# A change to a kernel

A Trainium2 kernel in raw Bass. Each change is traced through the code before it is run; then its result is given, and at the end why.

## The inputs

From the reference program:

~~~python
kernel_name = 'mk_decoder_postln_d2_seqx_r8_5cd9e2'
~~~

The reference program's inputs, by name, type and shape:

~~~text
x: float32 [32, 64, 128]
ctx_1024: float32 [32, 64, 128]
L0_attn_ln1_g: float32 [128]
L0_attn_ln1_b: float32 [128]
L0_attn_ln2_g: float32 [128]
L0_attn_ln2_b: float32 [128]
L0_attn_W1: float32 [128, 512]
L0_attn_b1: float32 [512]
L0_attn_W2: float32 [512, 128]
L0_attn_b2: float32 [128]
L0_xattn_Wq: float32 [128, 128]
L0_xattn_bq: float32 [128]
L0_xattn_Wk: float32 [128, 128]
L0_xattn_bk: float32 [128]
L0_xattn_Wv: float32 [128, 128]
L0_xattn_bv: float32 [128]
L0_xattn_Wo: float32 [128, 128]
L0_xattn_bo: float32 [128]
L0_ffn_wg: float32 [128, 8]
L0_ffn_w1: float32 [8, 128, 512]
L0_ffn_b1: float32 [8, 512]
L0_ffn_w2: float32 [8, 512, 128]
L0_ffn_b2: float32 [8, 128]
L1_attn_W_write: float32 [128, 128]
L1_attn_W_read: float32 [128, 128]
L1_attn_decay: float32 []
L1_attn_log_alpha: float32 []
L1_xattn_w: float32 [128]
L1_xattn_u: float32 [128]
L1_ffn_attention_mask: float32 [4, 1, 512, 512]
L1_ffn_position_ids: int32 [4, 512]
L1_ffn_router_w: float32 [128, 1]
L1_ffn_router_b: float32 [1]
L1_ffn_wq: float32 [128, 128]
L1_ffn_wk: float32 [128, 128]
L1_ffn_wv: float32 [128, 128]
L1_ffn_wo: float32 [128, 128]
L1_ffn_w1: float32 [128, 512]
L1_ffn_w2: float32 [512, 128]
L1_ffn_ln1: float32 [128]
L1_ffn_ln2: float32 [128]
~~~

## The kernel

This version passes the check below. Parts that the changes do not touch are left out, as marked.

~~~python
from contextlib import ExitStack
import numpy as np
import concourse.bass as bass
from concourse import mybir
F32 = mybir.dt.float32
BF16 = mybir.dt.bfloat16
I32 = mybir.dt.int32
ALU = mybir.AluOpType
ACT = mybir.ActivationFunctionType
AX = mybir.AxisListType.X
B, S, D = 32, 64, 128
T = B * S
P = 128
NT = T // P
NQ = NT // 4
H, HD = 16, 8
F = 512
FC = F // P
E, TOPK = 8, 2
CAP = TOPK * ((T + E - 1) // E)
LN_EPS = 1e-5
RMS_EPS = 1e-6
NEG = -1e30
KEEP = int(0.125 * S)
NSEL = KEEP - 1
BPS = P // KEEP
NS = B // BPS
BT = NT // NS
VW = 2 * (HD + 1)
def constants():
# ... lines 31 to 36 left out
    W = 16
    ok = (k[None] <= pos[:, None]) & (k[None] >= pos[:, None] - (W - 1)) & (k[None] <= 2 * pos[:, None] - (W - 1))
    c["window"] = np.where(ok, 0.0, NEG)
    npad = np.where(pos < W - 1, np.minimum(pos + 1, W - 1 - pos), 0)
# ... lines 41 to 51 left out
    c["row_index"] = np.tile(p[None, :], (P, 1))
    c["decay_steps"] = np.maximum(p[None, :] - 1 - p[:, None], 0)
    c["causal"] = same & (p[None, :] > p[:, None]) & (pos[:, None] > 0)
    c["steps"] = np.tile(np.maximum(k - 1.0, 0.0)[None], (P, 8))
    c["carry"] = np.tile((k > 0)[None], (P, 8))
    c["first_choice"] = np.tile(E - np.arange(E)[None], (P, 1))
    c["expert_base"] = np.tile((CAP * np.arange(E))[None], (P, 1))
# ... lines 59 to 62 left out
    c["inv_freq"] = np.tile((1.0 / np.float32(10000.0) ** (np.arange(0, HD, 2, dtype=np.float32) / np.float32(HD)))[None], (P, 1))
    c["scan_carry"] = np.tile((np.arange(2 * NT) > 0)[None], (P, E))
    at, cols = {}, []
# ... lines 66 to 68 left out
        at[name] = (n, a.shape[1])
# ... lines 70 to 72 left out
CONST_AT, CONST = constants()
def build(nc, io):
    with ExitStack() as ctx:
        def sb(name, shape, dt=F32):
            return ctx.enter_context(nc.sbuf_tensor(name, [P] + shape, dt))
        def sem(name):
            return ctx.enter_context(nc.semaphore(name))
        x_tok = sb("x_tok", [NT, D])
        x_side = sb("x_side", [NT, D])
        work = sb("work", [NT, D])
# ... lines 83 to 87 left out
        v_pair = sb("v_pair", [B, H // 2, VW])
        k_heads = sb("k_heads", [2, 2, 8, S])
        probs = sb("probs", [2, H * S])
        probsT = sb("probsT", [2, H * S])
        neg_max = sb("neg_max", [2, H])
        neg_max0 = sb("neg_max0", [4, H])
        pad_exp = sb("pad_exp", [4, H])
        denom = sb("denom", [2, H])
        r_denom = sb("r_denom", [2, H])
        stats = sb("stats", [NT, 6])
        mv = sb("mv", [NT, 2])
        var_e = sb("var_e", [NT, 1])
        rstd = sb("rstd", [NT, 1])
        neg_half = sb("neg_half", [NT])
        con = sb("con", [CONST.shape[1]])
        ident_bf = sb("ident_bf", [P], BF16)
# ... lines 104 to 137 left out
        ROUTE = {"onehot": 0, "logits": 256, "eq": 384, "gate": 512, "tot": 640, "run": 896, "at": 1152, "m0": 1408,
                 "m1": 1424, "c": 1440, "e": 1456, "gt": 1472, "tie": 1488, "ge": 1504}
        place = sb("place", [2, TOPK * NT], I32)
        expert_in = nc.dram_tensor("expert_in", (E * CAP + TOPK * T, D), F32, kind="Internal").ap()
        expert_out = nc.dram_tensor("expert_out", (E * CAP, D), F32, kind="Internal").ap()
        def expert_x(e):
            return q_diag[:, 2 * e:2 * e + 2].rearrange("p t g n -> p (t g) n")
        def expert_y(e):
            return probsT[:, e % 2, 0:512].rearrange("p (t d) -> p t d", d=D)
        def fetched(k, t):
            return x_side[:, t] if k == 0 else k_comp[:, t].rearrange("p g s -> p (g s)")
        def route(name, n):
            return routing[:, ROUTE[name]:ROUTE[name] + n]
        def sel(t):
            return mw1[:, t // 4, (t % 4) * P:(t % 4 + 1) * P]
        def selT(t):
            return mw1[:, 4 + t // 4, (t % 4) * P:(t % 4 + 1) * P]
        def rope_z(g, which, half):
            at = 3072 + g * 512 + which * 256 + half * P
            return hT_flat[:, at:at + P]
        def scrap(i):
            return probsT[:, :, :].rearrange("p a n -> p (a n)")[:, i * P:(i + 1) * P]
        def seqs(ap):
            return ap.rearrange("p (b s) -> p b s", s=S)
        def rec_b(q, i):
            return hT[:, q % 2, i]
        def con_at(name):
            a, n = CONST_AT[name]
            return con[:, a:a + n]
        ident = con_at("ident")
        COL = {"bq": 0, "bk": 2, "b1": 4, "u": 8, "w": 9, "ln1": 10, "ln2": 11, "router": 12, "decay": 13,
               "log_alpha": 14, "router_b": 15, "half_alpha": 16, "log_gamma": 17, "ed": 18, "eg": 19, "t": 20, "t2": 21, "t3": 22}
        def col(name, n=1):
            return cols[:, COL[name]:COL[name] + n]
        bank = ctx.enter_context(nc.psum_tensor("bank", [P, 8, 512], F32))
# ... lines 173 to 184 left out
        def names(stage, *what):
            return {n: sem(f"{stage}_{n}") for n in what}
        class Chain:
            def __init__(self, eng, s):
                self.eng, self.s, self.n = eng, s, 0
            def __call__(self, ins):
                self.n += 1
                ins.then_inc(self.s, 1)
                self.eng.wait_ge(self.s, self.n)
        def end_stage(eng, n):
            eng.drain().then_inc(stage_end, 1)
            eng.wait_ge(stage_end, 4 * n)
        ATT = ("spread", "scores", "shifted", "exp", "transposed", "evacuated", "weighted", "taken", "max", "pad")
        att = {s: names(s, *(ATT if s == "cross" else ATT[:-2])) for s in ("self", "cross", "slots")}
        LNS = ("stats", "rstd", "y", "yT", "yT_out")
        norm_sems = names("norm", *LNS)
        ln = {s: {**norm_sems, "tiles": NT * i, "quads": NQ * i}
              for i, s in enumerate(("ln1", "ln3", "ln4", "ln5", "ln6", "ln7", "ln8"))}
        ln["ln2"] = {**names("norm2", "stats", "rstd"), "tiles": 0, "quads": 0}
        s_h, s_hT, s_o, s_o_free, s_h_free = (sem(n) for n in ("ffn_h", "ffn_hT", "ffn_out", "ffn_out_free", "ffn_h_free"))
        s_mh, s_mhT, s_mo, s_mo_free, s_mh_free = (sem(n) for n in ("moe_h", "moe_hT", "moe_out", "moe_out_free", "moe_h_free"))
        s_side = sem("s_side")
        s_qkv, s_qv_free, s_k_free = sem("s_qkv"), sem("s_qv_free"), sem("s_k_free")
        s_oT, s_oTs, s_wo, s_wo_free = sem("s_oT"), sem("s_oTs"), sem("s_wo"), sem("s_wo_free")
        s_r = names("route", "logits", "chosen", "ranks", "gap", "exp", "slots")
        s_moe = names("experts", "zeroed", "placed", "turned", "xT", "out")
        s_moe_in = [sem(f"moe_in{e}") for e in range(E)]
# ... lines 212 to 217 left out
        block = ctx.enter_context(nc.Block())
        def head_view(ap):
            return ap.rearrange("p (h k) -> p h k", k=S)
        o_view = bank[:, 6, 0:H * (HD + 1)].rearrange("p (h e) -> p h e", e=HD + 1)
        def att_spread(pool, s, n):
            hm = con_at("head_of_row")[:, None, :, None].to_broadcast([P, 2, 8, S])
            for i in range(n):
                if i >= 2:
                    pool.wait_ge(s["scores"], i - 1)
                nc.gpsimd.tensor_tensor(k_heads[:, i % 2], k_comp[:, i, :, None, :].to_broadcast([P, 2, 8, S]),
                                        hm, ALU.mult).then_inc(s["spread"], 1)
        def att_pe(pe, s, n, mask_lhs, mask_of):
            def scores(i):
                pe.wait_ge(s["spread"], i + 1)
                if i >= 2:
                    pe.wait_ge(s["shifted"], i - 1)
                for g in (0, 1):
                    out = bank[:, 2 * (i % 2) + g, :]
                    nc.tensor.matmul(out, q_diag[:, i, g], k_heads[:, i % 2, g].rearrange("p h k -> p (h k)"),
                                     start=True, stop=False)
                    last = nc.tensor.matmul(out, mask_lhs, mask_of(i), start=False, stop=True)
                last.then_inc(s["scores"], 1)
            def turn(i):
                pe.wait_ge(s["exp"], i + 1)
                if i >= 1:
                    pe.wait_ge(s["evacuated"], i)
                for hp in range(H // 2):
                    last = nc.tensor.transpose(bank[:, 4 + hp // 4, (hp % 4) * P:(hp % 4 + 1) * P],
                                               probs[:, i % 2, hp * P:(hp + 1) * P], ident)
                last.then_inc(s["transposed"], 1)
            def weigh(i):
                pe.wait_ge(s["evacuated"], i + 1)
                if i >= 1:
                    pe.wait_ge(s["taken"], i)
                for b in (0, 1):
                    for hp in range(H // 2):
                        at = hp * P + b * S
                        last = nc.tensor.matmul(bank[b * S:(b + 1) * S, 6, hp * VW:(hp + 1) * VW],
                                                probsT[:, i % 2, at:at + S], v_pair[:, 2 * i + b, hp],
                                                start=True, stop=True)
                last.then_inc(s["weighted"], 1)
            for i in range(n + 2):
                if i < n:
                    scores(i)
                if 1 <= i <= n:
                    turn(i - 1)
                if i >= 2:
                    weigh(i - 2)
        def att_act(act, s, n, pad):
            def evac(i):
                act.wait_ge(s["transposed"], i + 1)
                if i >= 2:
                    act.wait_ge(s["weighted"], i - 1)
                nc.scalar.copy(probsT[:, i % 2], bank[:, 4:6, :].rearrange("p a n -> p (a n)")).then_inc(s["evacuated"], 1)
            for i in range(n):
                if i >= 1:
                    evac(i - 1)
                if pad:
                    act.wait_ge(s["max"], i + 1)
                    if i >= 4:
                        act.wait_ge(s["taken"], i - 3)
                    nc.scalar.activation(pad_exp[:, i % 4], neg_max0[:, i % 4], ACT.Exp).then_inc(s["pad"], 1)
                act.wait_ge(s["shifted"], i + 1)
                nc.scalar.activation(probs[:, i % 2], probs[:, i % 2], ACT.Exp).then_inc(s["exp"], 1)
            evac(n - 1)
        def att_dve(dve, s, n, pad, link):
            def shift(i):
                m = neg_max[:, i % 2]
                sc = bank[:, 2 * (i % 2):2 * (i % 2) + 2, :].rearrange("p a (h k) -> p (a h) k", k=S)
                dve.wait_ge(s["scores"], i + 1)
                link(nc.vector.tensor_reduce(m, sc, AX, ALU.max, negate=True))
                if pad:
                    link(nc.vector.tensor_scalar(m, m, con_at("pad_ceiling"), None, ALU.min))
                    if i >= 4:
                        dve.wait_ge(s["pad"], i - 3)
                    nc.vector.tensor_scalar(neg_max0[:, i % 4], m, 0.0, None, ALU.min).then_inc(s["max"], 1)
                if i >= 2:
                    dve.wait_ge(s["transposed"], i - 1)
                nc.vector.tensor_tensor(head_view(probs[:, i % 2]), sc, m[:, :, None].to_broadcast([P, H, S]),
                                        ALU.add).then_inc(s["shifted"], 1)
            def take(i):
                d, r = denom[:, i % 2], r_denom[:, i % 2]
                dve.wait_ge(s["weighted"], i + 1)
                if pad:
                    dve.wait_ge(s["pad"], i + 1)
                    link(nc.vector.scalar_tensor_tensor(d, pad_exp[:, i % 4], con_at("npad"), o_view[:, :, HD],
                                                        ALU.mult, ALU.add))
                    link(nc.vector.reciprocal(r, d))
                else:
                    link(nc.vector.reciprocal(r, o_view[:, :, HD]))
                nc.vector.tensor_tensor(work[:, i].rearrange("p (h d) -> p h d", d=HD), o_view[:, :, 0:HD],
                                        r[:, :, None].to_broadcast([P, H, HD]), ALU.mult).then_inc(s["taken"], 1)
            for i in range(n + 2):
                if i < n:
                    shift(i)
                if i >= 2:
                    take(i - 2)
        def ln_stats(s, t):
            def f(link):
                link(nc.vector.bn_stats(stats[:, t], work[:, t]))
                nc.vector.bn_aggr(mv[:, t], stats[:, t]).then_inc(s["stats"], 1)
            return f
        def ln_apply(dve, s, t, out):
            dve.wait_ge(s["rstd"], s["tiles"] + t + 1)
            return nc.vector.tensor_scalar(out, work[:, t], mv[:, t, 0:1], rstd[:, t], ALU.subtract, ALU.mult)
        def ln_dve(dve, s, link, head, tail, lag=2):
            for t in range(NT + lag):
                if t < NT:
                    head(t)
                    ln_stats(s, t)(link)
                if t >= lag:
                    tail(t - lag)
        def rstd_of(pool, s, t, link, eps=LN_EPS):
            pool.wait_ge(s["stats"], s["tiles"] + t + 1)
            link(nc.gpsimd.tensor_scalar(var_e[:, t], mv[:, t, 1:2], eps, None, ALU.add))
            nc.gpsimd.tensor_tensor(rstd[:, t], var_e[:, t], neg_half[:, t:t + 1], ALU.pow).then_inc(s["rstd"], 1)
        def ln_pool(pool, s, link, eps=LN_EPS):
            for t in range(NT):
                rstd_of(pool, s, t, link, eps)
        def ln_pe(pe, s, quad, src):
            bk = 6 + quad % 2
            if s["quads"] + quad >= 2:
                pe.wait_ge(s["yT_out"], s["quads"] + quad - 1)
            for j in range(4):
                t = 4 * quad + j
                pe.wait_ge(s["y"], s["tiles"] + t + 1)
                last = nc.tensor.transpose(bank[:, bk, j * P:(j + 1) * P], src[:, t], ident)
            last.then_inc(s["yT"], 1)
        def ln_act(act, s, quad):
            act.wait_ge(s["yT"], s["quads"] + quad + 1)
            nc.scalar.copy(xT[:, quad * 512:(quad + 1) * 512], bank[:, 6 + quad % 2, :]).then_inc(s["yT_out"], 1)
        LOADS = ((rows[:, :, :], "rows"), (cols[:, 0:16], "cols"), (aw1[:, :], "L0_attn_W1"),
# ... lines 350 to 354 left out
        N_W = len(LOADS)
        @block.sync
        def _(sp):
            sp.dma_start(con[:, :], io["const"]).then_inc(s_con, 16)
            sp.dma_start(k_comp[:, :, :, :], io["k_self"]).then_inc(s_attn_in, 16)
            sp.dma_start(q_diag[:, :, :, :], io["q_self"]).then_inc(s_attn_in, 16)
            sp.dma_start(v_pair[:, :, :, :], io["v_self"]).then_inc(s_attn_in, 16)
            sp.dma_start(x_tok[:, :, :], io["x"]).then_inc(s_x, 16)
            for dst, src in LOADS:
                sp.dma_start(dst, io[src]).then_inc(s_w, 16)
            sp.wait_ge(s_setup, 3)
            sp.dma_start(expert_in[0:E * CAP, :].rearrange("(n p) d -> p n d", p=P),
                         hT[:, 0, 0, None, 0:D].to_broadcast([P, E * CAP // P, D])).then_inc(s_moe["zeroed"], 16)
            sp.wait_ge(s_w, 16 * N_W)
            sp.wait_ge(s_x, 16)
# ... lines 370 to 376 left out
            for q in range(NQ):
                sp.wait_ge(ln["ln8"]["y"], ln["ln8"]["tiles"] + 4 * q + 4)
                sp.dma_start(io["out"][:, 4 * q:4 * q + 4], x_tok[:, 4 * q:4 * q + 4]).then_inc(s_out, 16)
            sp.wait_ge(s_out, 16 * NQ)
            sp.wait_ge(stage_end, 4)
        @block.gpsimd
        def _(pool):
# ... lines 384 to 386 left out
            link(nc.gpsimd.memset(hT[:, 0, 0, 0:D], 0.0))
            nc.gpsimd.memset(xT0[:, 0:1], 0.0).then_inc(s_setup, 1)
            pool.wait_ge(s_con, 16)
            pool.wait_ge(s_attn_in, 48)
            att_spread(pool, att["self"], NT)
            ln_pool(pool, ln["ln1"], link)
            for q in range(NQ):
                side = x_side[:, 4 * q:4 * q + 4]
                pool.wait_ge(ln["ln1"]["yT"], q + 1)
                tt(side, side, rows[:, 4:5].to_broadcast([P, 4, D]), ALU.add).then_inc(s_side, 1)
            for t in range(NT + 2):
                if t < NT:
                    rstd_of(pool, ln["ln2"], t, link)
                if t >= 2:
                    rstd_of(pool, ln["ln3"], t - 2, link)
            for q in range(NQ):
                pool.wait_ge(ln["ln3"]["y"], ln["ln3"]["tiles"] + 4 * q + 4)
                tt(x_side[:, 4 * q:4 * q + 4], x_tok[:, 4 * q:4 * q + 4], rows[:, 6:7].to_broadcast([P, 4, D]),
                   ALU.add).then_inc(s_side, 1)
# ... lines 406 to 409 left out
            for j in range(TOPK * NT):
                nc.gpsimd.indirect_dma_start(
                    out=expert_in[:, :], out_offset=bass.IndirectOffsetOnAxis(ap=place[:, 0, j:j + 1], axis=0),
                    in_=x_tok[:, j % NT], in_offset=None).then_inc(s_moe["placed"], 16)
            pool.wait_ge(s_moe["placed"], 16 * TOPK * NT)
            for b in (0, 1):
                pool.wait_ge(s_moe_st[b], 16 * (E // 2))
            for t in range(NT):
                for k in (0, 1):
                    nc.gpsimd.indirect_dma_start(
                        out=fetched(k, t), out_offset=None, in_=expert_out[:, :],
                        in_offset=bass.IndirectOffsetOnAxis(ap=place[:, 1, k * NT + t:k * NT + t + 1], axis=0))                        .then_inc(s_fetch[t % 4], 16)
                if t >= 2:
                    rstd_of(pool, ln["ln5"], t - 2, link)
            for t in range(NT - 2, NT):
                rstd_of(pool, ln["ln5"], t, link)
            ln_pool(pool, ln["ln6"], link, LN_EPS / 4)
            for q in range(NQ):
                if q >= 2:
                    pool.wait_ge(s_rec["sum"], q - 1)
                pool.wait_ge(s_rec["exp"], q + 1)
                tt(seqs(rec_b(q, 1))[:, :, 2:S], seqs(rec_b(q, 0))[:, :, 1:S - 1],
                   seqs(ctxT[:, q * 512:(q + 1) * 512])[:, :, 1:S - 1], ALU.mult).then_inc(s_rec["ekv"], 1)
                if q >= 1:
                    for t in range(4 * q - 4, 4 * q):
                        rstd_of(pool, ln["ln7"], t, link)
            for t in range(NT - 4, NT):
                rstd_of(pool, ln["ln7"], t, link)
            def rms(n):
                pool.wait_ge(s_slot["squares"], n)
                link(ts(slot_s[:, 2:4], slot_s[:, 0:2], 1.0 / D, RMS_EPS, ALU.mult, ALU.add))
                tt(slot_s[:, 4:6], slot_s[:, 2:4], neg_half[:, 0:2], ALU.pow).then_inc(s_slot["rms"], 1)
            rms(1)
            pool.wait_ge(s_slot["keys"], 1)
# ... lines 444 to 448 left out
        def _(pe):
            mm, tr = nc.tensor.matmul, nc.tensor.transpose
            def cols4(bk, j, n=P):
                return bank[:, bk, j * n:(j + 1) * n]
# ... lines 453 to 456 left out
            att_pe(pe, att["self"], NT, ident_bf[:, :], mb(0))
            pe.wait_ge(att["self"]["taken"], NT)
            pe.wait_ge(s_w, 16 * N_W)
            for q in range(NQ + 1):
# ... lines 461 to 480 left out
            for q in range(NQ):
# ... lines 482 to 487 left out
                for w, src, bk in ((wk, ctxT, b0 + 1), (wq, xT, b0)):
                    if src is xT:
                        pe.wait_ge(ln["ln3"]["yT_out"], ln["ln3"]["quads"] + q + 1)
                    sv = src[:, q * 512:(q + 1) * 512].rearrange("p (t b s) -> p t b s", b=2, s=S)
                    for g in (0, 1):
# ... lines 493 to 501 left out
            pe.wait_ge(s_qv_free, NQ)
            pe.wait_ge(s_k_free, NQ)
            att_pe(pe, att["cross"], NT, ident_bf[:, :], mb(1))
            for q in range(NQ + 3):
                if q < NQ:
                    if q >= 2:
                        pe.wait_ge(s_oTs, q - 1)
                    pe.wait_ge(att["cross"]["taken"], 4 * q + 4)
                    for j in range(4):
                        last = tr(cols4(q % 2, j), work[:, 4 * q + j], ident)
                    last.then_inc(s_oT, 1)
                if 1 <= q <= NQ:
                    u = q - 1
                    pe.wait_ge(s_oTs, u + 1)
                    if u >= 2:
                        pe.wait_ge(s_wo_free, 4 * (u - 1))
                    for j in range(4):
                        mm(cols4(2 + u % 2, j), probsT[:, u % 2, j * P:(j + 1) * P], wo[:, :], start=True, stop=True)\
                            .then_inc(s_wo, 1)
                if q == 2:
                    pe.wait_ge(att["cross"]["taken"], NT)
                if 2 <= q <= NQ + 1:
                    ln_pe(pe, ln["ln4"], q - 2, x_tok)
                if q >= 3:
                    u = q - 3
                    pe.wait_ge(ln["ln4"]["yT_out"], ln["ln4"]["quads"] + u + 1)
                    for t in range(4 * u, 4 * u + 4):
                        last = mm(bank[:, 5, t * E:(t + 1) * E], xT[:, t * P:(t + 1) * P], wg[:, :], start=True, stop=True)
            last.then_inc(s_r["logits"], 1)
            pe.wait_ge(s_r["chosen"], 1)
            oh = route("onehot", 2 * NT * E)
            mm(bank[:, 0, 0:256], con_at("earlier_row"), oh, start=True, stop=True).then_inc(s_r["ranks"], 1)
            mm(bank[:, 1, 0:256], con_at("ones"), oh, start=True, stop=True).then_inc(s_r["ranks"], 1)
            tr(bank[:, 3, 0:P], wcomb[:, P:2 * P], ident).then_inc(s_lin["w"], 1)
            pe.wait_ge(s_lin["w_sb"], 1)
            mm(bank[:, 2, 0:P], wcomb[:, 0:P], wcomb[:, 2 * P:3 * P], start=True, stop=True).then_inc(s_lin["w"], 1)
            pe.wait_ge(s_lin["w_sb"], 2)
            def turn_in(e):
                pe.wait_ge(s_moe_in[e], 16)
                if e >= 2:
                    pe.wait_ge(s_moe["xT"], e - 1)
                for j in range(4):
                    last = tr(cols4(6 + e % 2, j), expert_x(e)[:, j], ident)
                last.then_inc(s_moe["turned"], 1)
            turn_in(0)
            for e in range(E + 1):
                if e < E:
                    pe.wait_ge(s_moe["xT"], e + 1)
                    for f in range(FC):
                        if e >= 1:
                            pe.wait_ge(s_mhT, FC * (e - 1) + f + 1)
                        mm(bank[:, f], mw1[:, e, f * P:(f + 1) * P], probs[:, e % 2, 0:512], start=True, stop=True)                            .then_inc(s_mh, 1)
                if e + 1 < E:
                    turn_in(e + 1)
# ... lines 556 to 700 left out
        def _(act):
# ... lines 702 to 720 left out
                             ACT.Identity, bias=cols[:, COL["bk"] + g:COL["bk"] + g + 1])
                last.then_inc(s_k_free, 1)
            att_act(act, att["cross"], NT, True)
            for q in range(NQ + 2):
                if q < NQ:
                    act.wait_ge(s_oT, q + 1)
                    if q >= 2:
                        act.wait_ge(s_wo, 4 * (q - 1))
                    cp(probsT[:, q % 2, 0:512], bank[:, q % 2]).then_inc(s_oTs, 1)
                if q >= 2:
                    ln_act(act, ln["ln4"], q - 2)
            act.wait_ge(s_r["gap"], 1)
            A(route("e", NT), route("e", NT), ACT.Exp).then_inc(s_r["exp"], 1)
            link(A(col("t"), col("decay"), ACT.Exp, scale=-1.0))
            A(col("t3"), col("log_alpha"), ACT.Exp).then_inc(s_lin["consts"], 1)
            act.wait_ge(s_lin["one_plus"], 1)
            link(A(col("log_gamma"), col("t2"), ACT.Ln))
            link(nc.scalar.mul(col("log_gamma"), col("log_gamma"), -1.0))
            A(decay[:, :], con_at("decay_steps"), ACT.Exp, scale=col("log_gamma")).then_inc(s_lin["consts"], 1)
            act.wait_ge(s_lin["w"], 1)
            cp(wcomb[:, 2 * P:3 * P], bank[:, 3, 0:P]).then_inc(s_lin["w_sb"], 1)
            act.wait_ge(s_lin["w"], 2)
            cp(wcomb[:, 3 * P:4 * P], bank[:, 2, 0:P]).then_inc(s_lin["w_sb"], 1)
            def input_out(e):
                act.wait_ge(s_moe["turned"], e + 1)
                if e >= 2:
                    act.wait_ge(s_mh, FC * (e - 1))
                cp(probs[:, e % 2, 0:512], bank[:, 6 + e % 2]).then_inc(s_moe["xT"], 1)
            input_out(0)
            for e in range(E):
# ... lines 751 to 811 left out
        def _(dve):
# ... lines 813 to 820 left out
            dve.wait_ge(s_w, 16 * N_W)
            s = ln["ln1"]
            def head(t):
                link(tt(work[:, t], work[:, t], x_tok[:, t], ALU.add))
            def tail(t):
                link(ln_apply(dve, s, t, x_side[:, t]))
                link(tt(x_side[:, t], x_side[:, t], rows[:, 0], ALU.mult))
                tt(x_side[:, t], x_side[:, t], rows[:, 1], ALU.add).then_inc(s["y"], 1)
            ln_dve(dve, s, link, head, tail)
            for t in range(NT + 4):
                if t < NT:
                    dve.wait_ge(s_side, t // 4 + 1)
                    dve.wait_ge(s_o, t + 1 if t < 0 else 4 * (t // 4) + 4)
                    x = tt(work[:, t], bank[:, 4 + (t // 4) % 2, (t % 4) * P:(t % 4 + 1) * P], x_side[:, t], ALU.add)
                    x.then_inc(s_o_free, 1)
                    dve.wait_ge(s_o_free, t + 1)
                    ln_stats(ln["ln2"], t)(link)
                if 2 <= t < NT + 2:
                    u = t - 2
                    link(ln_apply(dve, ln["ln2"], u, work[:, u]))
                    link(tt(work[:, u], work[:, u], rows[:, 2], ALU.mult))
                    link(tt(work[:, u], work[:, u], rows[:, 3], ALU.add))
                    link(tt(work[:, u], work[:, u], x_tok[:, u], ALU.add))
                    ln_stats(ln["ln3"], u)(link)
                if t >= 4:
                    ln_apply(dve, ln["ln3"], t - 4, x_tok[:, t - 4]).then_inc(ln["ln3"]["y"], 1)
            for q in range(NQ):
                b0 = 3 * (q % 2)
                dve.wait_ge(s_qkv, q + 1)
# ... lines 850 to 862 left out
            def head(t):
                dve.wait_ge(s_wo, 4 * (t // 4) + 4)
                dve.wait_ge(s_side, NQ + t // 4 + 1)
                tt(work[:, t], bank[:, 2 + (t // 4) % 2, (t % 4) * P:(t % 4 + 1) * P], x_side[:, t], ALU.add).then_inc(s_wo_free, 1)
                dve.wait_ge(s_wo_free, t + 1)
            def tail(t):
                ln_apply(dve, ln["ln4"], t, x_tok[:, t]).then_inc(ln["ln4"]["y"], 1)
            ln_dve(dve, s, link, head, tail)
            def v3(name):
                return route(name, NT * E).rearrange("p (t e) -> p t e", e=E)
            def over_e(ap):
                return ap[:, :, None].to_broadcast([P, NT, E])
# ... lines 875 to 879 left out
            for k in (0, 1):
# ... lines 881 to 889 left out
                else:
                    last.then_inc(s_r["chosen"], 1)
            tt(route("e", NT), route("m1", NT), route("m0", NT), ALU.subtract).then_inc(s_r["gap"], 1)
            dve.wait_ge(s_r["exp"], 1)
            link(ts(route("m0", NT), route("e", NT), 1.0, None, ALU.add))
# ... lines 895 to 923 left out
            for e in range(E):
# ... lines 925 to 927 left out
                tt(expert_y(e), bank[:, 4 + e % 2].rearrange("p (t d) -> p t d", d=D),
                   mb2[:, e:e + 1].to_broadcast([P, 4, D]), ALU.add).then_inc(s_moe["out"], 1)
            def head(t):
                dve.wait_ge(s_fetch[t % 4], 32 * (t // 4 + 1))
                link(stt(work[:, t], fetched(0, t), route("m0", NT)[:, t:t + 1], x_tok[:, t], ALU.mult, ALU.add))
                link(stt(work[:, t], fetched(1, t), route("m1", NT)[:, t:t + 1], work[:, t], ALU.mult, ALU.add))
            def tail(t):
                ln_apply(dve, s, t, x_tok[:, t]).then_inc(s["y"], 1)
            ln_dve(dve, s, link, head, tail)
            s = ln["ln6"]
            for q in range(NQ + 2):
                if q < NQ:
                    dve.wait_ge(s_lin["scores"], q + 1)
                    if q >= 2:
                        dve.wait_ge(s_lin["read"], 4 * (q - 1))
                    tt(probs[:, q % 2, 0:512].rearrange("p (t n) -> p t n", n=P), bank[:, q % 2].rearrange("p (t n) -> p t n", n=P),
                       decay[:, None, :].to_broadcast([P, 4, P]), ALU.mult).then_inc(s_lin["masked"], 1)
                if 1 <= q <= NQ:
                    for t in range(4 * q - 4, 4 * q):
                        dve.wait_ge(s_lin["read"], 4 * q)
                        stt(work[:, t], bank[:, 4 + (q - 1) % 2, (t % 4) * P:(t % 4 + 1) * P], col("half_alpha"), x_tok[:, t],
                            ALU.mult, ALU.add).then_inc(s_lin["taken"], 1)
                        dve.wait_ge(s_lin["taken"], t + 1)
                        ln_stats(s, t)(link)
                if q >= 2:
                    for t in range(4 * q - 8, 4 * q - 4):
                        ln_apply(dve, s, t, x_tok[:, t]).then_inc(s["y"], 1)
            s = ln["ln7"]
            for j in (0, 1):
# ... lines 957 to 1014 left out
            def squares_of(src):
                for g in range(NS):
                    last = stt(scrap(g + 4 * (src is slot_x)), src[:, g], 1.0, src[:, g], ALU.mult, ALU.mult,
                               accum_out=slot_s[:, g:g + 1])
                last.then_inc(s_slot["squares"], 1)
            def scaled(src, n):
                dve.wait_ge(s_slot["rms"], n)
                for g in range(NS):
                    last = ts(hT_flat[:, g * P:(g + 1) * P], src[:, g], slot_s[:, 4 + g:5 + g], None, ALU.mult)
                last.then_inc(s_slot["hn"], 1)
# ... lines 1025 to 1074 left out
            s = ln["ln8"]
            def head(t):
                dve.wait_ge(s_sel["back"], t // 4 + 1)
                link(stt(work[:, t], x_tok[:, t], ge[:, t:t + 1], bank[:, 4 + t // 4, (t % 4) * P:(t % 4 + 1) * P], ALU.mult, ALU.add))
            def tail(t):
                ln_apply(dve, s, t, x_tok[:, t]).then_inc(s["y"], 1)
            ln_dve(dve, s, link, head, tail)
            end_stage(dve, 1)
def lay_out(i):
# ... lines 1084 to 1099 left out
    a["rows"] = np.tile(np.stack([f(n) for n in ("L0_attn_ln1_g", "L0_attn_ln1_b", "L0_attn_ln2_g", "L0_attn_ln2_b",
                                                 "L0_attn_b2", "L0_xattn_bv", "L0_xattn_bo", "L0_xattn_bo")])[None], (P, 1, 1))
    one = lambda n: np.broadcast_to(f(n).reshape(1, 1), (P, 1))
    two = lambda n: np.tile(f(n).reshape(2, 64).T, (2, 1))
# ... lines 1104 to 1115 left out
    a["mb2"] = np.tile(f("L0_ffn_b2")[None], (P, 1, 1))
# ... lines 1117 to 1129 left out
def kernel(**inputs):
    import concourse.bacc as bacc
    from concourse.bass_utils import run_bass_kernel_spmd
    nc = bacc.Bacc("TRN2", target_bir_lowering=False, num_devices=1)
    arrays = {f"in_{n}": v for n, v in lay_out(inputs).items()}
    io = {n[3:]: nc.dram_tensor(n, v.shape, mybir.dt.from_np(v.dtype), kind="ExternalInput").ap() for n, v in arrays.items()}
    io["out"] = nc.dram_tensor("out", (P, NT, D), F32, kind="ExternalOutput").ap()
    build(nc, io)
    r = run_bass_kernel_spmd(nc, [arrays], core_ids=[0])
    return np.ascontiguousarray(np.asarray(r.results[0]["out"]).transpose(1, 0, 2)).reshape(B, S, D)
~~~

## The check

Each version is built for the chip and then run in the instruction-level simulator with its race detector on. The run must end, and the outputs must be finite and agree with the reference within bounds. A version can fail by a data race, a semaphore race, a deadlock, NaN or inf, wrong values, a read of memory that it has not written, or a refusal by the build. The simulator fills memory that was never written with NaN and refuses most reads of bytes that still belong to an earlier tile.

## Change 1, to the kernel above

~~~diff
--- before.py
+++ after.py
@@ -90,14 +90,15 @@
         probs = sb("probs", [2, H * S])
         probsT = sb("probsT", [2, H * S])
         neg_max = sb("neg_max", [2, H])
+        neg_cap = sb("neg_cap", [2, H])
         neg_max0 = sb("neg_max0", [4, H])
         pad_exp = sb("pad_exp", [4, H])
         denom = sb("denom", [2, H])
         r_denom = sb("r_denom", [2, H])
         stats = sb("stats", [NT, 6])
         mv = sb("mv", [NT, 2])
-        var_e = sb("var_e", [NT, 1])
-        rstd = sb("rstd", [NT, 1])
+        var_e = sb("var_e", [NT])
+        rstd = sb("rstd", [NT])
         neg_half = sb("neg_half", [NT])
         con = sb("con", [CONST.shape[1]])
         ident_bf = sb("ident_bf", [P], BF16)
@@ -187,10 +188,14 @@
         class Chain:
             def __init__(self, eng, s):
                 self.eng, self.s, self.n = eng, s, 0
-            def __call__(self, ins):
+            def mark(self, ins):
                 self.n += 1
                 ins.then_inc(self.s, 1)
-                self.eng.wait_ge(self.s, self.n)
+                return self.n
+            def wait(self, n):
+                self.eng.wait_ge(self.s, n)
+            def __call__(self, ins):
+                self.wait(self.mark(ins))
         def end_stage(eng, n):
             eng.drain().then_inc(stage_end, 1)
             eng.wait_ge(stage_end, 4 * n)
@@ -205,7 +210,7 @@
         s_mh, s_mhT, s_mo, s_mo_free, s_mh_free = (sem(n) for n in ("moe_h", "moe_hT", "moe_out", "moe_out_free", "moe_h_free"))
         s_side = sem("s_side")
         s_qkv, s_qv_free, s_k_free = sem("s_qkv"), sem("s_qv_free"), sem("s_k_free")
-        s_oT, s_oTs, s_wo, s_wo_free = sem("s_oT"), sem("s_oTs"), sem("s_wo"), sem("s_wo_free")
+        s_oT, s_oTs, s_wo = sem("s_oT"), sem("s_oTs"), sem("s_wo")
         s_r = names("route", "logits", "chosen", "ranks", "gap", "exp", "slots")
         s_moe = names("experts", "zeroed", "placed", "turned", "xT", "out")
         s_moe_in = [sem(f"moe_in{e}") for e in range(E)]
@@ -218,7 +223,8 @@
         block = ctx.enter_context(nc.Block())
         def head_view(ap):
             return ap.rearrange("p (h k) -> p h k", k=S)
-        o_view = bank[:, 6, 0:H * (HD + 1)].rearrange("p (h e) -> p h e", e=HD + 1)
+        def o_view(i):
+            return bank[:, 6 + i % 2, 0:H * VW].rearrange("p (a b h e) -> p a b h e", b=2, h=2, e=HD + 1)
         def att_spread(pool, s, n):
             hm = con_at("head_of_row")[:, None, :, None].to_broadcast([P, 2, 8, S])
             for i in range(n):
@@ -247,14 +253,12 @@
                 last.then_inc(s["transposed"], 1)
             def weigh(i):
                 pe.wait_ge(s["evacuated"], i + 1)
-                if i >= 1:
-                    pe.wait_ge(s["taken"], i)
-                for b in (0, 1):
-                    for hp in range(H // 2):
-                        at = hp * P + b * S
-                        last = nc.tensor.matmul(bank[b * S:(b + 1) * S, 6, hp * VW:(hp + 1) * VW],
-                                                probsT[:, i % 2, at:at + S], v_pair[:, 2 * i + b, hp],
-                                                start=True, stop=True)
+                if i >= 2:
+                    pe.wait_ge(s["taken"], i - 1)
+                for hp in range(H // 2):
+                    last = nc.tensor.matmul(bank[:, 6 + i % 2, 2 * hp * VW:2 * (hp + 1) * VW],
+                                            probsT[:, i % 2, hp * P:(hp + 1) * P], v_pair[:, 2 * i:2 * i + 2, hp],
+                                            start=True, stop=True)
                 last.then_inc(s["weighted"], 1)
             for i in range(n + 2):
                 if i < n:
@@ -281,59 +285,80 @@
                 nc.scalar.activation(probs[:, i % 2], probs[:, i % 2], ACT.Exp).then_inc(s["exp"], 1)
             evac(n - 1)
         def att_dve(dve, s, n, pad, link):
-            def shift(i):
-                m = neg_max[:, i % 2]
-                sc = bank[:, 2 * (i % 2):2 * (i % 2) + 2, :].rearrange("p a (h k) -> p (a h) k", k=S)
-                dve.wait_ge(s["scores"], i + 1)
-                link(nc.vector.tensor_reduce(m, sc, AX, ALU.max, negate=True))
-                if pad:
-                    link(nc.vector.tensor_scalar(m, m, con_at("pad_ceiling"), None, ALU.min))
-                    if i >= 4:
-                        dve.wait_ge(s["pad"], i - 3)
-                    nc.vector.tensor_scalar(neg_max0[:, i % 4], m, 0.0, None, ALU.min).then_inc(s["max"], 1)
-                if i >= 2:
-                    dve.wait_ge(s["transposed"], i - 1)
-                nc.vector.tensor_tensor(head_view(probs[:, i % 2]), sc, m[:, :, None].to_broadcast([P, H, S]),
-                                        ALU.add).then_inc(s["shifted"], 1)
-            def take(i):
-                d, r = denom[:, i % 2], r_denom[:, i % 2]
-                dve.wait_ge(s["weighted"], i + 1)
-                if pad:
-                    dve.wait_ge(s["pad"], i + 1)
-                    link(nc.vector.scalar_tensor_tensor(d, pad_exp[:, i % 4], con_at("npad"), o_view[:, :, HD],
-                                                        ALU.mult, ALU.add))
-                    link(nc.vector.reciprocal(r, d))
-                else:
-                    link(nc.vector.reciprocal(r, o_view[:, :, HD]))
-                nc.vector.tensor_tensor(work[:, i].rearrange("p (h d) -> p h d", d=HD), o_view[:, :, 0:HD],
-                                        r[:, :, None].to_broadcast([P, H, HD]), ALU.mult).then_inc(s["taken"], 1)
-            for i in range(n + 2):
-                if i < n:
-                    shift(i)
-                if i >= 2:
-                    take(i - 2)
+            def step(i, j):
+                if i is not None:
+                    m, capped = neg_max[:, i % 2], neg_cap[:, i % 2]
+                    sc = bank[:, 2 * (i % 2):2 * (i % 2) + 2, :].rearrange("p a (h k) -> p (a h) k", k=S)
+                    dve.wait_ge(s["scores"], i + 1)
+                    have_m = link.mark(nc.vector.tensor_reduce(m, sc, AX, ALU.max, negate=True))
+                if j is not None:
+                    d, r = denom[:, j % 2], r_denom[:, j % 2]
+                    sums = o_view(j)[:, :, 0, :, HD]
+                    dve.wait_ge(s["weighted"], j + 1)
+                    if pad:
+                        dve.wait_ge(s["pad"], j + 1)
+                        have_d = link.mark(nc.vector.scalar_tensor_tensor(
+                            d.rearrange("p (a h) -> p a h", h=2), pad_exp[:, j % 4].rearrange("p (a h) -> p a h", h=2),
+                            con_at("npad"), sums, ALU.mult, ALU.add))
+                    else:
+                        have_r = link.mark(nc.vector.reciprocal(r.rearrange("p (a h) -> p a h", h=2), sums))
+                if i is not None:
+                    link.wait(have_m)
+                    if pad:
+                        if i >= 4:
+                            dve.wait_ge(s["pad"], i - 3)
+                        nc.vector.tensor_scalar(neg_max0[:, i % 4], m, 0.0, None, ALU.min).then_inc(s["max"], 1)
+                        have_m = link.mark(nc.vector.tensor_scalar(capped, m, con_at("pad_ceiling"), None, ALU.min))
+                        m = capped
+                if j is not None and pad:
+                    link.wait(have_d)
+                    have_r = link.mark(nc.vector.reciprocal(r, d))
+                if i is not None:
+                    link.wait(have_m)
+                    if i >= 2:
+                        dve.wait_ge(s["transposed"], i - 1)
+                    nc.vector.tensor_tensor(head_view(probs[:, i % 2]), sc, m[:, :, None].to_broadcast([P, H, S]),
+                                            ALU.add).then_inc(s["shifted"], 1)
+                if j is not None:
+                    link.wait(have_r)
+                    for b in (0, 1):
+                        w = slice(64 * b, 64 * b + 64)
+                        last = nc.vector.tensor_tensor(
+                            work[w, j].rearrange("p (a h d) -> p a h d", h=2, d=HD), o_view(j)[w, :, b, :, 0:HD],
+                            r_denom[w, j % 2].rearrange("p (a h) -> p a h", h=2)[:, :, :, None].to_broadcast([64, H // 2, 2, HD]),
+                            ALU.mult)
+                    last.then_inc(s["taken"], 1)
+            for i in range(n + 3):
+                step(i if i < n else None, i - 3 if i >= 3 else None)
         def ln_stats(s, t):
             def f(link):
                 link(nc.vector.bn_stats(stats[:, t], work[:, t]))
                 nc.vector.bn_aggr(mv[:, t], stats[:, t]).then_inc(s["stats"], 1)
             return f
         def ln_apply(dve, s, t, out):
-            dve.wait_ge(s["rstd"], s["tiles"] + t + 1)
-            return nc.vector.tensor_scalar(out, work[:, t], mv[:, t, 0:1], rstd[:, t], ALU.subtract, ALU.mult)
-        def ln_dve(dve, s, link, head, tail, lag=2):
+            dve.wait_ge(s["rstd"], s["quads"] + t // 4 + 1)
+            return nc.vector.tensor_scalar(out, work[:, t], mv[:, t, 0:1], rstd[:, t:t + 1], ALU.subtract, ALU.mult)
+        def ln_dve(dve, s, link, head, tail, lag=8):
+            summed, told = {}, {}
             for t in range(NT + lag):
                 if t < NT:
-                    head(t)
-                    ln_stats(s, t)(link)
+                    summed[t] = link.mark(head(t))
+                if 1 <= t <= NT:
+                    link.wait(summed[t - 1])
+                    told[t - 1] = link.mark(nc.vector.bn_stats(stats[:, t - 1], work[:, t - 1]))
+                if 2 <= t <= NT + 1:
+                    link.wait(told[t - 2])
+                    nc.vector.bn_aggr(mv[:, t - 2], stats[:, t - 2]).then_inc(s["stats"], 1)
                 if t >= lag:
                     tail(t - lag)
-        def rstd_of(pool, s, t, link, eps=LN_EPS):
-            pool.wait_ge(s["stats"], s["tiles"] + t + 1)
-            link(nc.gpsimd.tensor_scalar(var_e[:, t], mv[:, t, 1:2], eps, None, ALU.add))
-            nc.gpsimd.tensor_tensor(rstd[:, t], var_e[:, t], neg_half[:, t:t + 1], ALU.pow).then_inc(s["rstd"], 1)
+        def rstd_of(pool, s, q, link, eps=LN_EPS):
+            t = 4 * q
+            pool.wait_ge(s["stats"], s["tiles"] + t + 4)
+            link(nc.gpsimd.tensor_scalar(var_e[:, t:t + 4], mv[:, t:t + 4, 1], eps, None, ALU.add))
+            nc.gpsimd.tensor_tensor(rstd[:, t:t + 4], var_e[:, t:t + 4], neg_half[:, t:t + 4], ALU.pow).then_inc(s["rstd"], 1)
         def ln_pool(pool, s, link, eps=LN_EPS):
-            for t in range(NT):
-                rstd_of(pool, s, t, link, eps)
+            for q in range(NQ):
+                rstd_of(pool, s, q, link, eps)
         def ln_pe(pe, s, quad, src):
             bk = 6 + quad % 2
             if s["quads"] + quad >= 2:
@@ -394,11 +419,11 @@
                 side = x_side[:, 4 * q:4 * q + 4]
                 pool.wait_ge(ln["ln1"]["yT"], q + 1)
                 tt(side, side, rows[:, 4:5].to_broadcast([P, 4, D]), ALU.add).then_inc(s_side, 1)
-            for t in range(NT + 2):
-                if t < NT:
-                    rstd_of(pool, ln["ln2"], t, link)
-                if t >= 2:
-                    rstd_of(pool, ln["ln3"], t - 2, link)
+            for q in range(NQ + 1):
+                if q < NQ:
+                    rstd_of(pool, ln["ln2"], q, link)
+                if q >= 1:
+                    rstd_of(pool, ln["ln3"], q - 1, link)
             for q in range(NQ):
                 pool.wait_ge(ln["ln3"]["y"], ln["ln3"]["tiles"] + 4 * q + 4)
                 tt(x_side[:, 4 * q:4 * q + 4], x_tok[:, 4 * q:4 * q + 4], rows[:, 6:7].to_broadcast([P, 4, D]),
@@ -419,10 +444,9 @@
                     nc.gpsimd.indirect_dma_start(
                         out=fetched(k, t), out_offset=None, in_=expert_out[:, :],
                         in_offset=bass.IndirectOffsetOnAxis(ap=place[:, 1, k * NT + t:k * NT + t + 1], axis=0))                        .then_inc(s_fetch[t % 4], 16)
-                if t >= 2:
-                    rstd_of(pool, ln["ln5"], t - 2, link)
-            for t in range(NT - 2, NT):
-                rstd_of(pool, ln["ln5"], t, link)
+                if t % 4 == 1 and t >= 5:
+                    rstd_of(pool, ln["ln5"], t // 4 - 1, link)
+            rstd_of(pool, ln["ln5"], NQ - 1, link)
             ln_pool(pool, ln["ln6"], link, LN_EPS / 4)
             for q in range(NQ):
                 if q >= 2:
@@ -431,10 +455,8 @@
                 tt(seqs(rec_b(q, 1))[:, :, 2:S], seqs(rec_b(q, 0))[:, :, 1:S - 1],
                    seqs(ctxT[:, q * 512:(q + 1) * 512])[:, :, 1:S - 1], ALU.mult).then_inc(s_rec["ekv"], 1)
                 if q >= 1:
-                    for t in range(4 * q - 4, 4 * q):
-                        rstd_of(pool, ln["ln7"], t, link)
-            for t in range(NT - 4, NT):
-                rstd_of(pool, ln["ln7"], t, link)
+                    rstd_of(pool, ln["ln7"], q - 1, link)
+            rstd_of(pool, ln["ln7"], NQ - 1, link)
             def rms(n):
                 pool.wait_ge(s_slot["squares"], n)
                 link(ts(slot_s[:, 2:4], slot_s[:, 0:2], 1.0 / D, RMS_EPS, ALU.mult, ALU.add))
@@ -502,7 +524,7 @@
             pe.wait_ge(s_qv_free, NQ)
             pe.wait_ge(s_k_free, NQ)
             att_pe(pe, att["cross"], NT, ident_bf[:, :], mb(1))
-            for q in range(NQ + 3):
+            for q in range(NQ + 4):
                 if q < NQ:
                     if q >= 2:
                         pe.wait_ge(s_oTs, q - 1)
@@ -514,16 +536,14 @@
                     u = q - 1
                     pe.wait_ge(s_oTs, u + 1)
                     if u >= 2:
-                        pe.wait_ge(s_wo_free, 4 * (u - 1))
+                        pe.wait_ge(ln["ln4"]["stats"], ln["ln4"]["tiles"] + 4 * (u - 1))
                     for j in range(4):
                         mm(cols4(2 + u % 2, j), probsT[:, u % 2, j * P:(j + 1) * P], wo[:, :], start=True, stop=True)\
                             .then_inc(s_wo, 1)
-                if q == 2:
-                    pe.wait_ge(att["cross"]["taken"], NT)
-                if 2 <= q <= NQ + 1:
-                    ln_pe(pe, ln["ln4"], q - 2, x_tok)
-                if q >= 3:
-                    u = q - 3
+                if 3 <= q <= NQ + 2:
+                    ln_pe(pe, ln["ln4"], q - 3, x_tok)
+                if q >= 4:
+                    u = q - 4
                     pe.wait_ge(ln["ln4"]["yT_out"], ln["ln4"]["quads"] + u + 1)
                     for t in range(4 * u, 4 * u + 4):
                         last = mm(bank[:, 5, t * E:(t + 1) * E], xT[:, t * P:(t + 1) * P], wg[:, :], start=True, stop=True)
@@ -721,14 +741,14 @@
                              ACT.Identity, bias=cols[:, COL["bk"] + g:COL["bk"] + g + 1])
                 last.then_inc(s_k_free, 1)
             att_act(act, att["cross"], NT, True)
-            for q in range(NQ + 2):
+            for q in range(NQ):
                 if q < NQ:
                     act.wait_ge(s_oT, q + 1)
                     if q >= 2:
                         act.wait_ge(s_wo, 4 * (q - 1))
                     cp(probsT[:, q % 2, 0:512], bank[:, q % 2]).then_inc(s_oTs, 1)
-                if q >= 2:
-                    ln_act(act, ln["ln4"], q - 2)
+            for q in range(NQ):
+                ln_act(act, ln["ln4"], q)
             act.wait_ge(s_r["gap"], 1)
             A(route("e", NT), route("e", NT), ACT.Exp).then_inc(s_r["exp"], 1)
             link(A(col("t"), col("decay"), ACT.Exp, scale=-1.0))
@@ -821,13 +841,13 @@
             dve.wait_ge(s_w, 16 * N_W)
             s = ln["ln1"]
             def head(t):
-                link(tt(work[:, t], work[:, t], x_tok[:, t], ALU.add))
+                return tt(work[:, t], work[:, t], x_tok[:, t], ALU.add)
             def tail(t):
                 link(ln_apply(dve, s, t, x_side[:, t]))
                 link(tt(x_side[:, t], x_side[:, t], rows[:, 0], ALU.mult))
                 tt(x_side[:, t], x_side[:, t], rows[:, 1], ALU.add).then_inc(s["y"], 1)
             ln_dve(dve, s, link, head, tail)
-            for t in range(NT + 4):
+            for t in range(NT + 12):
                 if t < NT:
                     dve.wait_ge(s_side, t // 4 + 1)
                     dve.wait_ge(s_o, t + 1 if t < 0 else 4 * (t // 4) + 4)
@@ -835,15 +855,15 @@
                     x.then_inc(s_o_free, 1)
                     dve.wait_ge(s_o_free, t + 1)
                     ln_stats(ln["ln2"], t)(link)
-                if 2 <= t < NT + 2:
-                    u = t - 2
+                if 6 <= t < NT + 6:
+                    u = t - 6
                     link(ln_apply(dve, ln["ln2"], u, work[:, u]))
                     link(tt(work[:, u], work[:, u], rows[:, 2], ALU.mult))
                     link(tt(work[:, u], work[:, u], rows[:, 3], ALU.add))
                     link(tt(work[:, u], work[:, u], x_tok[:, u], ALU.add))
                     ln_stats(ln["ln3"], u)(link)
-                if t >= 4:
-                    ln_apply(dve, ln["ln3"], t - 4, x_tok[:, t - 4]).then_inc(ln["ln3"]["y"], 1)
+                if t >= 12:
+                    ln_apply(dve, ln["ln3"], t - 12, x_tok[:, t - 12]).then_inc(ln["ln3"]["y"], 1)
             for q in range(NQ):
                 b0 = 3 * (q % 2)
                 dve.wait_ge(s_qkv, q + 1)
@@ -863,8 +883,7 @@
             def head(t):
                 dve.wait_ge(s_wo, 4 * (t // 4) + 4)
                 dve.wait_ge(s_side, NQ + t // 4 + 1)
-                tt(work[:, t], bank[:, 2 + (t // 4) % 2, (t % 4) * P:(t % 4 + 1) * P], x_side[:, t], ALU.add).then_inc(s_wo_free, 1)
-                dve.wait_ge(s_wo_free, t + 1)
+                return tt(work[:, t], bank[:, 2 + (t // 4) % 2, (t % 4) * P:(t % 4 + 1) * P], x_side[:, t], ALU.add)
             def tail(t):
                 ln_apply(dve, ln["ln4"], t, x_tok[:, t]).then_inc(ln["ln4"]["y"], 1)
             ln_dve(dve, s, link, head, tail)
@@ -930,7 +949,7 @@
             def head(t):
                 dve.wait_ge(s_fetch[t % 4], 32 * (t // 4 + 1))
                 link(stt(work[:, t], fetched(0, t), route("m0", NT)[:, t:t + 1], x_tok[:, t], ALU.mult, ALU.add))
-                link(stt(work[:, t], fetched(1, t), route("m1", NT)[:, t:t + 1], work[:, t], ALU.mult, ALU.add))
+                return stt(work[:, t], fetched(1, t), route("m1", NT)[:, t:t + 1], work[:, t], ALU.mult, ALU.add)
             def tail(t):
                 ln_apply(dve, s, t, x_tok[:, t]).then_inc(s["y"], 1)
             ln_dve(dve, s, link, head, tail)
@@ -1075,7 +1094,7 @@
             s = ln["ln8"]
             def head(t):
                 dve.wait_ge(s_sel["back"], t // 4 + 1)
-                link(stt(work[:, t], x_tok[:, t], ge[:, t:t + 1], bank[:, 4 + t // 4, (t % 4) * P:(t % 4 + 1) * P], ALU.mult, ALU.add))
+                return stt(work[:, t], x_tok[:, t], ge[:, t:t + 1], bank[:, 4 + t // 4, (t % 4) * P:(t % 4 + 1) * P], ALU.mult, ALU.add)
             def tail(t):
                 ln_apply(dve, s, t, x_tok[:, t]).then_inc(s["y"], 1)
             ln_dve(dve, s, link, head, tail)
~~~

### Trace

**Step 1. Hunks in order.**
- SBUF: `neg_cap` added (2·16 fp32, 128 B per partition); `var_e` and `rstd` become `[P, NT]`.
- `Chain` splits into `mark` and `wait`.
- `s_wo_free` removed.
- `o_view(i)` selects bank 6 or 7, 288 columns.
- `weigh`: one matmul per head pair, covering both batches.
- `att_dve`: fused `step(i, i-3)`, two half-partition `work` writes.
- `ln_apply`, `rstd_of`, `ln_pool`: `rstd` counts quads; `ln_dve` lag 8, staggered statistics.
- Pool: ln2/ln3, ln5 and ln7 by quad.
- PE and ACT: ln4 loop rescheduled; bank release through `stats`.
- DVE: heads return instructions; ln2/ln3 lags are 6 and 12.

**Step 2. Sizes.** T=2048, so NT=16 and NQ=4. VW=18, and 8·36=288 columns fit one 512-column bank. With a=8, b=2, h=2, e=9, the product is 288. SBUF growth is small.

**Step 3. Does the merged matmul give the same numbers?** Row (b,s) times `v_pair[:, 2*i:2*i+2, hp]` gives columns (b',h,e). The take reads b'=b for the values on each 64-row half. `sums` takes b'=0 for all rows, which is equal if column HD holds ones in both batches. The fill is in left-out lines (v_self, and DVE for cross), so it is not guessed at. Output and moving operand both have 36 elements per partition. Each half-width `tensor_tensor` has one SBUF input, and all its operands start at 0 or 64.

**Step 4. Does `neg_max0` change by reading uncapped m?** Formerly min(min(m,c),0), now min(m,0). These agree for c ≥ 0. The value of `pad_ceiling` is left out; a fully masked row gives 0 whenever c ≥ 0.

**Step 5. Attention cycle?** DVE step i waits for scores(i) and weigh(i-3). PE issues weigh(i-3) in trip i-1, before scores(i). It needs evac(i-3) and `taken` ≥ i-4, the latter from take(i-5) in DVE step i-2. First trips: steps 0 to 2 take nothing; step 3 takes 0, after weigh(0) of PE trip 2. Step 8 takes 5, whose weigh needed take(3) from step 6. Last: weigh(15) needs take(13), done in step 16, and take(15) is in step 18. ACT's pad(i) needs take(i-4), in step i-1. No cycle.

**Step 6. Buffer reuse.** `r_denom[j%2]` is rewritten in take j+2 after weigh(j+2), which waited for `taken` ≥ j+1. `neg_max[i%2]` is rewritten after scores(i+2), which waited for `shifted` ≥ i+1. Bank 6+i%2 is rewritten after take(i-2). The `taken` increment sits on the second half-write only; the PSUM page of the Trainium skill gives VectorE a strict FIFO queue, so the first half precedes it. The same order covers `link.wait` of a lower count with a later mark in flight.

**Step 7. `ln_dve`, lag 8.** Aggregation of tile 4q+3 is in trip 4q+5; its quad's first apply is in trip 4q+8. For q=0: trips 5 and 8. For q=3: trips 17 and 20, of 24. No cycle. `head` to `bn_stats` to `bn_aggr` are each linked.

**Step 8. ln2 and ln3 share `mv` and `rstd`.** Pool order: ln2 q0, ln2 q1, ln3 q0, ln2 q2, ln3 q1, ln2 q3, ln3 q2, ln3 q3. DVE apply ln2(0) is at t=6, after stats at t=3. Apply ln2(8) at t=14 needs ln3 stats(3) from t=9 and ln2 stats(11) from t=11. Apply ln3(0) at t=12 needs stats from t=9. Apply ln3(12) at t=24 needs stats from t=21. `mv[:, u]` is overwritten only after the apply that waited for Pool's quad. Closed.

**Step 9. ln4 without `s_wo_free`.** PE u=2 waits for ln4 stats 32+4. Aggregation 3 is in DVE trip 5, whose head needs `s_wo` 8, from u=0 and 1. u=3 needs stats 32+8, in trip 9, whose head needs `s_wo` 12 from u=2. `ln_pe` quad 0 at q=3 needs y of tile 3 in trip 11, which again needs only 12. ACT's four copies precede `ln_act(0)`, and the fourth needs `s_wo` 8 and `s_oT` 4, both available by q=3. The removed `pe.wait_ge(att["cross"]["taken"], NT)` is replaced at q=3 by `pe.wait_ge(att["cross"]["taken"], 4 * q + 4)`, which is 16, ahead of the first `ln_pe` into bank 6. Closed.

**Step 10. ln5 on Pool, liveness.** Rstd q0 is at Pool t=5 and needs aggregation 3 in DVE trip 5, whose `head(5)` needs fetch 5. That fetch is issued just before the rstd. Likewise for t=9 and t=13. No deadlock.

**Step 11. What did the removed per-tile wait in that loop order?** Fetches use `.then_inc(s_fetch[t % 4], 16)`, two per tile. DVE waits `dve.wait_ge(s_fetch[t % 4], 32 * (t // 4 + 1))`, so tile 0 waits for `s_fetch[0]` ≥ 32. Tile 4 increments the same semaphore.

Before the change, Pool trip 3 ran `rstd_of(..., 1)`, waiting for stats of tile 1. DVE had then passed its tile-0 wait before fetch 4 was issued in trip 4. In general, fetch t+4 followed stats of tile t+1.

After the change, trips 0 to 4 contain no wait: the condition `t % 4 == 1 and t >= 5` first holds at t=5, after fetch 5 is issued. Tile 0's two DMAs and tile 4's two DMAs can all be in flight on `s_fetch[0]`, together adding 64. DVE's wait for 32 may be met by a mixture of the four.

**Step 12. Could DMA order save it?** All go through the Pool queue. The Trainium skill's DMA page ("Two DMAs through the same engine are not ordered", and the passage on two in-flight DMAs sharing one semaphore) says that one queue does not order completion, and that a later DMA's early engine increments can fill an earlier count. No wait on `s_fetch` or on a DVE semaphore stands between fetch 0 and fetch 4. Tile 5 with tile 1 on `s_fetch[1]` has the same gap. The suspicion stands: `stt(work[:, t], fetched(0, t), ...)` may also read a tile that has not landed.

**Step 13. Remaining places.** ln6: trip q makes stats of quad q-1 and then applies quad q-2, so quad rstd suffices. ln7's DVE lines are left out. ln8 uses banks 4 to 7 under `s_sel["back"]` and the lag of step 7.

**Step 14. Forecast.** The attention rewrite and the ln4 release are likely to hold. The unordered increments on `s_fetch[0]` exist on every schedule, because no instruction orders DVE's 32-wait before fetch 4. A detector that tracks ordering should report them as a semaphore race; the possible stale read is a consequence of the same gap. The two-dimensional moving operand and the ones columns are lesser uncertainties.

Verdict before the run: it fails with a semaphore race (chance of passing: 6 in 100).

### Result

The version failed with a semaphore race.

~~~text
SemaphoreRace: DVE (I-4194) waits for semaphore $183 moe_fetched0 >= 32, which can be met by Pool (I-370) (incremented it to 16), Pool (I-373) (incremented it to 32) and also by Pool (I-394) (incremented it to 48), Pool (I-397) (incremented it to 64): on hardware the wait may pass after either.
~~~

## Trying a fix

Step 11 found it: DVE's wait for `moe_fetched0` >= 32 belongs to tile 0. Pool I-370 and I-373 are likely its fetches, and I-394 and I-397 likely tile 4's. A repair must order fetch t after DVE's wait for tile t-4, on all four semaphores.

~~~diff
--- before.py
+++ after.py
@@ -441,4 +441,6 @@
                 pool.wait_ge(s_moe_st[b], 16 * (E // 2))
             for t in range(NT):
+                if t >= 4:
+                    pool.wait_ge(ln["ln5"]["stats"], ln["ln5"]["tiles"] + t - 3)
                 for k in (0, 1):
                     nc.gpsimd.indirect_dma_start(
~~~

Count 48 + t - 3 includes tile t-4's aggregation, which DVE issues in trip t-2, after its wait for that tile's fetch. That trip needs fetches only up to t-2, already issued, and its applies need quads whose rstd Pool computed earlier, so no cycle forms. The quad rstd stays. The remaining risk is a fault hidden in left-out lines of the later stages, such as ln7 or the slots attention. Chance of passing: 85 in 100.

The patched version passed the check.

The run confirms that the added wait removes the reported race and that no other fault stops the check; the patched version was not run on a chip. It cures the fault and keeps the quad-sized rstd. It gives up some of Pool's run-ahead: fetch t now follows DVE's trip t-2. A Pool wait on `s_fetch[t % 4]` for `32 * (t // 4)` before fetch t would also order the increments, so the try's "must" is too strict: a repair may instead order fetch t after the increments that DVE's wait for tile t-4 counts.

## Why change 1 failed

The deciding rule is in the Trainium skill's DMA page: in-flight DMAs sharing a semaphore can fill each other's count, because engines finish independently. Before the change `rstd_of(pool, ln["ln5"], t - 2, link)` protected the fetches, since its statistics came after DVE's wait for the earlier tile. A chip could pass the unprotected wait early and read stale rows (not run).

The trace in hindsight. The forecast was right. Step 11 decided it, and step 12 closed the escape through queue order. By recount only the pairs of tiles 0 and 4 and of tiles 1 and 5 lacked order; from fetch 6 on, the quad waits that begin at t = 5 supply it. The message names only `moe_fetched0`. Steps 3 and 4 rested on left-out fills and on `pad_ceiling`. The patched version keeps the attention and ln4 rewrites and passes, so in the simulator those doubts close.

To carry over. When a per-tile wait in a loop that also issues DMAs is coarsened, check whether it alone kept the DMAs of tiles sharing a semaphore apart: where the consumer waits tile by tile and not once for the total, each reuse must follow the consumer's wait for the earlier tile, or the increments which that wait counts.
